# A change to a kernel

A Trainium2 kernel in raw Bass. Each change is traced through the code before it is run; then its result is given, and at the end why.

## The inputs

The reference program's inputs, by name, type and shape:

~~~text
x: float32 [4, 1024, 1024]
ctx_1024: float32 [4, 1024, 512]
g_xattn: float32 [1]
g_ffn: float32 [1]
L0_xattn_Wq: float32 [128, 512]
L0_xattn_bq: float32 [128]
L0_xattn_Wk: float32 [128, 512]
L0_xattn_bk: float32 [128]
L0_ffn_W: float32 [1024, 1024]
L0_ffn_b: float32 [1024]
L0_ffn_lora_A: float32 [8, 16, 1024]
L0_ffn_lora_B: float32 [8, 1024, 16]
L0_ffn_gate_w: float32 [8, 1024]
L0_ffn_gate_b: float32 [8]
~~~

## The kernel

This version passes the check below. Parts that the changes do not touch are left out, as marked.

~~~python
from contextlib import ExitStack
import concourse.bass as bass
from concourse import mybir
F32 = mybir.dt.float32
F32R = mybir.dt.float32r
F16 = mybir.dt.float16
U32 = mybir.dt.uint32
I32 = mybir.dt.int32
ALU = mybir.AluOpType
ACT = mybir.ActivationFunctionType
AX = mybir.AxisListType
RMAX = bass.bass_isa.ReduceOp.max
P = 128
BANK = 512
B, L, D = 4, 1024, 1024
N, C, DH = 1024, 512, 128
EX, R = 8, 16
ER = EX * R
EPS = 1e-5
TILES = L // P
STEPS = B * TILES
KD = D // P
KC = C // P
HB = BANK // P
# ... lines 25 to 27 left out
EXPONENT = 0x7F800000
GATE_LINKS = 11
SEGMENTS = [(0, 0, 2, "project", False), (0, 4, 2, "softmax", True),
# ... lines 31 to 40 stand in the diff
        if looped and n not in straight:
            with eng.Fori(0, pairs) as i:
                for u in range(2):
# ... lines 44 to 48 left out
def wait(eng, sem, value):
    if isinstance(value, int) and value <= 0:
        return
# ... lines 52 to 57 stand in the diff
                   gate_w, gate_b, out):
    x_tiles = x.rearrange("b (t p) d -> (b t) p d", p=P)
    out_tiles = out.rearrange("b (t p) d -> (b t) p d", p=P)
    ctx_pairs = ctx_tokens.rearrange("b (q t p) c -> (b q) p t c", p=P, t=2)
    PAIRS = B * N // (2 * P)
    with ExitStack() as stack:
        def sb(name, shape, dt):
            return stack.enter_context(nc.sbuf_tensor(name, shape, dt))
        def sem(name):
            return stack.enter_context(nc.semaphore(name))
        attnT = [sb(f"attnT{v}", [P, 2, KD, L], F16) for v in range(2)]
# ... lines 69 to 82 stand in the diff
        row_norm = sb("row_norm", [P, D], F32)
        row_split = sb("row_split", [P, 2, D], F16)
        out_row = sb("out_row", [P, D], F32)
# ... lines 86 to 89 left out
        bqk = sb("bqk", [P, 2], F32)
        g_in = sb("g_in", [P, 2], F32)
        tanh_g = sb("tanh_g", [P, 2], F32)
        bound_parts = sb("bound_parts", [P, 10], F32)
# ... lines 94 to 98 left out
        scale = sb("scale", [P, 2], F32)
# ... lines 100 to 119 left out
        gap = sb("gap", [P, 1], F32)
        gap_exp = sb("gap_exp", [P, 1], F32)
        gate_den = sb("gate_den", [P, 1], F32)
        gate_inv = sb("gate_inv", [P, 1], F32)
        gate_top = sb("gate_top", [P, 2], F32)
        gate_of = sb("gate_of", [P, 3, EX], F32)
# ... lines 126 to 146 stand in the diff
            name, at = PREP[n]
            ps = half(ps_t, n % 2)
            if name == "lora_b":
                return bT[:, part, at * BANK:(at + 1) * BANK], ps, 1.0
# ... lines 151 to 162 stand in the diff
        first_ctx_loaded = [sem(f"first_ctx_loaded{n}") for n in range(4)]
        ctx_loaded, lora_b_loaded = sem("ctx_loaded"), sem("lora_b_loaded")
        x_loaded = [sem(f"x_loaded{u}") for u in range(2)]
        out_stored = sem("out_stored")
        consts_ready, ident_zero, ident_ready, bias_row_ready = map(sem, (
            "consts_ready", "ident_zero", "ident_ready", "bias_row_ready"))
# ... lines 169 to 178 stand in the diff
        probs_t = [sem(f"probs_t{v}") for v in range(2)]
        x_hi, x_lo, x_t = map(sem, ("x_hi", "x_lo", "x_t"))
        x1_hi, x1_lo, x1_t = map(sem, ("x1_hi", "x1_lo", "x1_t"))
        attn_ready, x1_half, ffn_ready, out_half = map(sem, (
            "attn_ready", "x1_half", "ffn_ready", "out_half"))
        ln_sem = {k: [sem(f"{k}_{w}") for w in ("bn_ready", "mv_ready", "var_ready", "rstd_ready",
# ... lines 185 to 187 left out
        ga_ready, ga_copied, gate_chain, gap_ready, gap_exp_ready, h_ready, h_t, h_hi, h_lo = map(
# ... lines 189 to 192 left out
        def _(sp):
            def pass_when(ready, n):
                wait(sp, ready, n)
                sp.sem_inc(sp_passed, 1)
            def transpose_halves(dst, src, hi_ready, lo_ready, n, done):
                for part, ready in enumerate((hi_ready, lo_ready)):
                    pass_when(ready, n)
                    sp.dma_start_transpose(dst(part), src[:, part, :]).then_inc(done, 16)
# ... lines 201 to 206 stand in the diff
            sp.dma_start(wqk_in[:, 1, :], Wk).then_inc(wqk_loaded, 16)
            for pair in range(4):
                sp.dma_start(first_ctx[pair], ctx_pairs[pair]).then_inc(first_ctx_loaded[pair], 16)
            for n, v in enumerate((bq, bk)):
                sp.dma_start(bqk[:, n:n + 1], v.rearrange("(p a) -> p a", a=1)) \
                    .then_inc(small_loaded, 16)
# ... lines 213 to 221 left out
            sp.dma_start(gate_bias[:], gate_b.partition_broadcast(P)).then_inc(bias_loaded, 16)
            sp.dma_start(bias_row[:], bias.partition_broadcast(P)).then_inc(bias_loaded, 16)
            sp.wait_ge(wqk_t, 2)
            for t in range(TILES):
                sp.dma_start(lora_b_in[:, t], lora_B.rearrange("e (t p) r -> t p e r", p=P)[t]) \
# ... lines 227 to 239 stand in the diff
                if kind == "softmax":
                    probs_out(j, 0, probs_split, (b + 1) % 2, col)
                pair = 4 * (b + 1) + 2 * i + u
# ... lines 243 to 251 stand in the diff
                if kind == "softmax":
                    probs_out(j + 1, 1, probs_split, (b + 1) % 2, col + 1)
# ... lines 254 to 256 left out
            sp.wait_ge(out_half, 2 * STEPS - 2)
# ... lines 258 to 264 left out
        def _(pool):
# ... lines 266 to 276 left out
            def rsqrt(k, n):
                _, _, var, rstd = ln[k]
# ... lines 279 to 284 stand in the diff
            pool.tensor_scalar(bias_row[:], bias_row[:], tanh_g[:, 1:2], 1.0, ALU.mult, ALU.mult) \
                .then_inc(bias_row_ready, 1)
# ... lines 287 to 296 stand in the diff
        @block.scalar
        def _(act):
# ... lines 299 to 315 stand in the diff
                act.activation(row, ps[:], ACT.Exp, bias=neg_max[:, v:v + 1],
                               accum_out=row_sum[:, v:v + 1]).then_inc(exp_ready, 1)
            def probs_out(j, v, row, split, *t_before):
                act.wait_ge(inv_ready, j + 1)
                if t_before:
                    wait(act, *t_before)
                act.activation(split[:, 0, :], row, ACT.Copy, scale=inv_sum[:, v:v + 1]) \
                    .then_inc(probs_hi, 1)
            def norm_out(k, n, t_before, hi):
# ... lines 325 to 378 stand in the diff
                j = TILES * (b + 1) + 4 * i + 2 * u
# ... lines 380 to 414 stand in the diff
            def lo_out(dst, hi, src, ready, n, done, scale=1.0):
# ... lines 416 to 437 stand in the diff
                dve.tensor_reduce(neg_max[:, v:v + 1], ps[:], AX.X, ALU.max, negate=True) \
                    .then_inc(max_ready, 1)
            def inv_row_sum(j, v):
                dve.wait_ge(exp_ready, j + 1)
                dve.tensor_scalar(sum_scaled[:, v:v + 1], row_sum[:, v:v + 1], 1.0 / PROB_SCALE,
                                  None, ALU.mult).then_inc(sum_ready, 1)
                dve.wait_ge(sum_ready, j + 1)
                dve.reciprocal(inv_sum[:, v:v + 1], sum_scaled[:, v:v + 1]).then_inc(inv_ready, 1)
            def probs_out(j, v, row, split):
                lo_out(split[:, 1, :], split[:, 0, :], row, probs_hi, j + 1, probs_lo,
                       scale=inv_sum[:, v:v + 1])
            def ln_bn(k, src, h):
                dve.bn_stats(ln[k][0][:, 6 * h:6 * h + 6], half(src, h)).then_inc(ln_sem[k][0], 1)
            def ln_var(k, n):
                bn, mv, var, _ = ln[k]
# ... lines 453 to 458 left out
            def ln_norm(k, n, src):
                _, mv, _, rstd = ln[k]
# ... lines 461 to 463 left out
            def norm_out(n, hi, lo):
                dve.wait_ge(hi, n + 1)
                dve.tensor_tensor(row_split[:, 1, :], row_norm[:], row_split[:, 0, :],
                                  ALU.subtract).then_inc(lo, 1)
# ... lines 468 to 488 left out
            def gates(s):
# ... lines 490 to 525 left out
                wait(dve, h_t, s)
                dve.tensor_tensor(h_row[:].rearrange("p (e r) -> p e r", e=EX),
                                  ga[:, 0:ER].rearrange("p (e r) -> p e r", e=EX),
                                  gate_of[:, 2, :].unsqueeze(2).to_broadcast([P, EX, R]),
                                  ALU.mult).then_inc(h_ready, 1)
# ... lines 531 to 545 stand in the diff
                dve.tensor_copy(bound[:, 1:2], bound_parts[:, 8:9]).then_inc(scales_ready, 1)
                dve.wait_ge(scales_ready, 2)
                dve.tensor_tensor(bound[0:EX, 1:2], bound_parts[0:EX, 8:9], bound_parts[0:EX, 9:10],
                                  ALU.max).then_inc(dve_bound, 1)
            def weight_scales():
# ... lines 551 to 565 left out
                dve.tensor_scalar(logit_coef[:], pow2[:, 1:2], 1.0 / (NORM_SCALE * W_TOP), None,
                                  ALU.mult).then_inc(scales_ready, 1)
                dve.tensor_scalar(lora_coef[:], pow2[:, 1:2], inv_pow2[:, 0:1], None, ALU.mult) \
                    .then_inc(scales_ready, 1)
                dve.tensor_scalar(scale[:], inv_pow2[:], W_TOP, None, ALU.mult) \
                    .then_inc(scales_ready, 1)
                dve.wait_ge(scales_ready, 10)
# ... lines 573 to 620 stand in the diff
                    q_split(j, 0, col)
                    q_split(j + 1, 1, col + 1)
# ... lines 623 to 628 left out
                    ln_var("x", s + 1)
                if kind == "softmax":
# ... lines 631 to 653 stand in the diff
                    inv_row_sum(j + 1, 1)
                    probs_out(j + 1, 1, exp_row[:], probs_split)
# ... lines 656 to 662 stand in the diff
            h_out(STEPS - 1)
            finish(STEPS - 1, 1)
        @block.tensor
        def _(pe):
            PASSES = ((0, 0), (0, 1), (1, 0))
            def product(ps, lhs, rhs, first, last):
                for n, (a, c) in enumerate(PASSES):
                    mm = pe.matmul(ps, lhs(a), rhs(c), start=first and n == 0,
                                   stop=last and n == len(PASSES) - 1)
                return mm
            def transposes(h, blocks):
# ... lines 674 to 681 stand in the diff
                for k in ks:
                    product(half(ps_ffn, h), lambda a: x1T[u][:, a, k, :],
                            lambda c: wT[:, c, k, h * BANK:(h + 1) * BANK], k == 0, False)
            def gate_products(s, u):
                pe.wait_ge(x1_t, 32 * s + 32)
                wait(pe, out_half, 2 * s)
                for k in range(KD):
                    mm = product(ps_ffn[:, BANK:BANK + ER + EX], lambda a: x1T[u][:, a, k, :],
                                 lambda c: agT[:, c, k, :], k == 0, k == KD - 1)
                mm.then_inc(ga_ready, 1)
            def gated_transpose(s):
                pe.wait_ge(h_ready, s + 1)
                pe.transpose(ps_ffn[:, BANK:BANK + ER], h_row[:], ident[:]).then_inc(h_t, 1)
            def lora(h):
# ... lines 696 to 734 stand in the diff
            for n in range(2):
                transposes(n, [wqk_in[:, n, k * P:(k + 1) * P] for k in range(KC)]) \
                    .then_inc(wqk_t, 1)
            for f in range(TILES):
                if f % 2 == 0:
                    pe.wait_ge(first_ctx_loaded[f // 2], 16)
                if f < 2:
# ... lines 742 to 783 stand in the diff
                            pe.wait_ge(k_lo, 2 * (b + 2))
                            pe.wait_ge(q_copied, 2 * (b + 2))
                        pe.wait_ge(exp_ready, j - 1)
                        scores(j, 0, ps_score)
# ... lines 788 to 795 stand in the diff
                            ctx_transpose(ctx_in[:, v, :], half(ps_t, v))
# ... lines 797 to 823 stand in the diff
                    linear(1 - u, 0, range(1, KD))
                if kind == "project" and u == 1:
                    wait(pe, exp_ready, TILES * (b + 1))
# ... lines 827 to 837 stand in the diff
            gate_products(STEPS - 1, 1)
            pe.wait_ge(out_half, 2 * STEPS - 3)
            linear(1, 0, range(KD))
            gated_transpose(STEPS - 1)
            pe.wait_ge(h_lo, STEPS)
# ... lines 843 to 849 left out
def kernel(**inputs):
# ... lines 851 to 856 left out
    for name in _INS:
        a = _np.ascontiguousarray(inputs[name])
        arrays[f"in_{name}_dram"] = a
        args.append(nc.dram_tensor(f"in_{name}_dram", a.shape, _mybir.dt.from_np(a.dtype),
                                   kind="ExternalInput").ap())
# ... lines 862 to 867 left out
~~~

## The check

Each version is built for the chip and then run in the instruction-level simulator with its race detector on. The run must end, and the outputs must be finite and agree with the reference within bounds. A version can fail by a data race, a semaphore race, a deadlock, NaN or inf, wrong values, a read of memory that it has not written, or a refusal by the build. The simulator fills memory that was never written with NaN and refuses most reads of bytes that still belong to an earlier tile. The race detector takes semaphore waits and drains, with what follows from them, as order. Queue order serves between TensorE's matmuls and transposes, except in the row-tile case below; on another engine it does not order a compute instruction's write after an earlier compute instruction's read, whatever the distance. It also counts as data races, when nothing orders them, two engines on one PSUM bank and 32-partition quadrant, reads included; two matmuls from different row tiles of one tiling mode into one bank and quadrant; and two Pool instructions in which different Q7 cores both read or both write the same 16 partitions, the cores being counted from each operand's start partition. A wait on an engine's compute instruction covers its earlier compute instructions. Most reads of SBUF or PSUM bytes last written under another tensor's name are refused, padding included.

## Change 1, to the kernel above

~~~diff
--- before.py
+++ after.py
@@ -31,10 +31,7 @@
             (1, 0, 2, "project", True), (1, 4, 2, "softmax", True),
             (2, 0, 2, "project", True), (2, 4, 2, "softmax", True),
             (3, 0, 3, None, True), (3, 6, 1, None, False)]
-PREP = ([("lora_b", 0), ("lora_b", 1), ("lora_a", 0), ("lora_a", 1), ("gate", 0)]
-        + [("w", n) for n in range(2 * TILES)])
-PREP_AT = {0: [(h, k) for h in range(2) for k in range(KD)], 1: [(0, k) for k in range(5)]}
-PREP_FIRST = {0: 0, 1: len(PREP_AT[0])}
+PREP = [("lora_b", 0), ("lora_b", 1), ("lora_a", 0), ("lora_a", 1), ("gate", 0)]
 def run_steps(eng, step, straight=()):
     for n, (b, first, pairs, kind, looped) in enumerate(SEGMENTS):
         base = TILES * b + first
@@ -52,6 +49,8 @@
     eng.wait_ge(sem, value)
 def at_least(s, n):
     return not isinstance(s, int) or s >= n
+def gates_early(s):
+    return at_least(s, 2)
 def has_next(s):
     return not (isinstance(s, int) and s + 1 >= STEPS)
 def flamingo_block(nc, x, ctx_tokens, g_xattn, g_ffn, Wq, bq, Wk, bk, W, bias, lora_A, lora_B,
@@ -69,14 +68,14 @@
         wT = sb("wT", [P, 2, KD, D], F16)
         agT = sb("agT", [P, 2, KD, ER + EX], F16)
         bT = sb("bT", [P, 2, D], F32R)
-        xT = sb("xT", [P, 2, KD, P], F16)
+        xT_tile = sb("xT", [P, 2, KD, P], F16)
         x1T = [sb(f"x1T{u}", [P, 2, KD, P], F16) for u in range(2)]
         ctxT = sb("ctxT", [P, 2, KC, BANK], F32R)
         wqkT = sb("wqkT", [P, 2, 2, KC, DH], F32R)
         kT = sb("kT", [P, 2, N], F32R)
         qT = sb("qT", [P, L], F32)
-        q_tile = [sb(f"q_tile{v}", [P, 2, P], F32R) for v in range(2)]
-        hT = sb("hT", [P, 2, P], F32R)
+        q_tile = sb("q_tile", [P, HB, 2, P], F32R)
+        hT = q_tile[:, 2]
         ctx_in = sb("ctx_in", [P, 2, C], F32)
         x_in = [sb(f"x_in{u}", [P, D], F32) for u in range(2)]
         x1 = [sb(f"x1_{u}", [P, D], F32) for u in range(2)]
@@ -126,21 +125,31 @@
         h_row = sb("h_row", [P, ER], F32)
         w_in = attnT[1][:].rearrange("p a k m -> p (a k m)").bitcast(F32) \
             .rearrange("p (t m) -> p t m", t=TILES)
+        w_split = [r.bitcast(F16).rearrange("p (a m) -> p a m", a=2) for r in
+                   [qT[:]] + [w_in[:, t, :] for t in range(TILES - 1)]]
+        w_junk = wT[:].rearrange("p a k m -> p (a k m)").bitcast(F32) \
+            .rearrange("p (t m) -> p t m", t=TILES)
         wqk_in = x1[0][:].rearrange("p (a c) -> p a c", a=2)
         lora_b_in = x1[0][:].rearrange("p (t e r) -> p t e r", t=TILES, e=EX)
         lora_a_in = x1[1]
         gate_in = x1T[0][:].rearrange("p a k l -> p (a k l)").bitcast(F32)
+        more_ctxT = bT[:].rearrange("p a (k n) -> p a k n", k=KC)
         first_ctx = [ctx_in[:]] + [t.rearrange("p (t c) -> p t c", t=2) for t in (
             exp_row[:], out_row[:],
             probs_split[:].rearrange("p a n -> p (a n)").bitcast(F32))]
         exp_rows = [exp_row[:], out_row[:]]
         probs_splits = [probs_split[:], x1T[1][:].rearrange("p a k l -> p a (k l)")]
+        second_xT = out_row[:].bitcast(F16).rearrange("p (a k l) -> p a k l", a=2, k=KD)
         ps_attn = stack.enter_context(nc.psum_tensor("ps_attn", [P, 2 * BANK], F32))
         ps_ffn = stack.enter_context(nc.psum_tensor("ps_ffn", [P, 2 * BANK], F32))
         ps_score = stack.enter_context(nc.psum_tensor("ps_score", [P, 2 * BANK], F32))
         ps_t = stack.enter_context(nc.psum_tensor("ps_t", [P, 2 * BANK], F32))
         def half(ps, h):
             return ps[:, h * BANK:(h + 1) * BANK]
+        def xT(s):
+            return second_xT if isinstance(s, int) and s == 1 else xT_tile
+        def first_ctx_at(f):
+            return (more_ctxT, f - HB) if f in (HB, HB + 1) else (ctxT[:], f % 6)
         def first_ps(f):
             return half((ps_t, ps_t, ps_ffn, ps_ffn)[f % 4], f % 2)
         def prep_parts(n, part):
@@ -151,12 +160,8 @@
             if name == "lora_a":
                 return (agT[:, part, HB * at:HB * at + HB, 0:ER],
                         ps.rearrange("p (k n) -> p k n", k=HB), scale[:, 1:2])
-            if name == "gate":
-                return (agT[:, part, :, ER:ER + EX],
-                        ps[:, 0:KD * EX].rearrange("p (k n) -> p k n", k=KD), scale[:, 1:2])
-            tile, h = at // 2, at % 2
-            return (wT[:, part, HB * h:HB * h + HB, tile * P:(tile + 1) * P],
-                    ps.rearrange("p (k n) -> p k n", k=HB), scale[:, 0:1])
+            return (agT[:, part, :, ER:ER + EX],
+                    ps[:, 0:KD * EX].rearrange("p (k n) -> p k n", k=KD), scale[:, 1:2])
         wqk_loaded, ab_loaded, small_loaded, bias_loaded = map(sem, (
             "wqk_loaded", "ab_loaded", "small_loaded", "bias_loaded"))
         w_loaded = [sem(f"w_loaded{n}") for n in range(TILES // 2)]
@@ -169,10 +174,13 @@
         tanh_ready, act_bound, dve_bound, bound_reduced, scales_ready = map(sem, (
             "tanh_ready", "act_bound", "dve_bound", "bound_reduced", "scales_ready"))
         wqk_t, wqk_hi, wqk_lo = map(sem, ("wqk_t", "wqk_hi", "wqk_lo"))
+        w_scaled, w_hi, w_lo = map(sem, ("w_scaled", "w_hi", "w_lo"))
+        w_t = [sem(f"w_t{n}") for n in range(3)]
         prep_t, prep_hi, prep_lo = map(sem, ("prep_t", "prep_hi", "prep_lo"))
         ctx_t, ctx_hi, ctx_lo = map(sem, ("ctx_t", "ctx_hi", "ctx_lo"))
         k_ready, q_ready, k_hi, k_lo, q_copied = map(sem, (
             "k_ready", "q_ready", "k_hi", "k_lo", "q_copied"))
+        first_q_lo = sem("first_q_lo")
         q_hi, q_lo, scores_ready, max_ready, exp_ready, sum_ready, inv_ready = map(sem, (
             "q_hi", "q_lo", "scores_ready", "max_ready", "exp_ready", "sum_ready", "inv_ready"))
         probs_hi, probs_lo = sem("probs_hi"), sem("probs_lo")
@@ -201,6 +209,11 @@
             def probs_out(j, v, src, par, col):
                 transpose_halves(lambda part: attnT[par][:, part, :, bass.ds(col * P, P)],
                                  src, probs_hi, probs_lo, j + 1, probs_t[v])
+            def weights(t):
+                transpose_halves(lambda part: wT[:, part, :, t * P:(t + 1) * P], w_split[t],
+                                 w_hi, w_lo, t + 1, w_t[(t > 0) + (t >= HB)])
+            def x_rows(s):
+                transpose_halves(lambda part: xT(s)[:, part], row_split, x_hi, x_lo, s + 1, x_t)
             def load_x(s, u):
                 sp.dma_start(x_in[u][:], x_tiles[s]).then_inc(x_loaded[u], 16)
             sp.dma_start(wqk_in[:, 0, :], Wq).then_inc(wqk_loaded, 16)
@@ -227,13 +240,26 @@
                     .then_inc(lora_b_loaded, 16)
             sp.wait_ge(ctx_t, 2)
             sp.dma_start(ctx_in[:], ctx_pairs[4]).then_inc(ctx_loaded, 16)
-            transpose_halves(lambda part: xT[:, part], row_split, x_hi, x_lo, 1, x_t)
-            with sp.Fori(0, TILES // 2) as i:
+            x_rows(0)
+            sp.wait_ge(q_ready, 2)
+            with sp.Fori(0, TILES // 2 - 2) as i:
                 for v in range(2):
                     probs_out(2 * i + v, v, probs_splits[v], 0, 2 * i + v)
+            for j in range(TILES - 4, TILES):
+                probs_out(j, j % 2, probs_splits[j % 2], 0, j)
+                if j % 2:
+                    weights((j - TILES + 4) // 2)
             def step(s, b, kind, i, u):
                 j = TILES * (b + 1) + 4 * i + 2 * u
                 col = 4 * i + 2 * u
+                first = isinstance(s, int) and s == 0
+                if first:
+                    x_rows(1)
+                    for t in range(2, 6):
+                        weights(t)
+                if isinstance(s, int) and s == 1:
+                    for t in range(6, TILES):
+                        weights(t)
                 if at_least(s, 2):
                     sp.wait_ge(out_half, 2 * s - 2)
                     sp.dma_start(out_tiles[s - 2], out_row[:]).then_inc(out_stored, 16)
@@ -243,9 +269,9 @@
                 if kind == "project" and not (isinstance(pair, int) and pair + 1 >= PAIRS):
                     sp.wait_ge(ctx_t, 2 * pair + 2)
                     sp.dma_start(ctx_in[:], ctx_pairs[pair + 1]).then_inc(ctx_loaded, 16)
-                if has_next(s):
+                if has_next(s) and not first:
                     pass_when(attn_ready, 2 * s + 2)
-                    transpose_halves(lambda part: xT[:, part], row_split, x_hi, x_lo, s + 2, x_t)
+                    x_rows(s + 1)
                 if not (isinstance(s, int) and s + 2 >= STEPS):
                     sp.wait_ge(x1_half, 2 * s + 2)
                     load_x(s + 2, u)
@@ -279,6 +305,15 @@
                 pool.wait_ge(ln_sem[k][2], n + 1)
                 pool.tensor_tensor(rstd[:], var[:], minus_half[:], ALU.pow) \
                     .then_inc(ln_sem[k][3], 1)
+            def w_rows(t):
+                pool.tensor_scalar(w_in[:, t, :], w_in[:, t, :], scale[:, 0:1], 1.0, ALU.mult,
+                                   ALU.mult).then_inc(w_scaled, 1)
+                pool.wait_ge(w_scaled, t + 1)
+                wait(pool, w_lo, t)
+                pool.tensor_copy(w_split[t][:, 0, :], w_in[:, t, :]).then_inc(w_hi, 1)
+                pool.wait_ge(w_hi, t + 1)
+                pool.tensor_tensor(w_split[t][:, 1, :], w_in[:, t, :], w_split[t][:, 0, :],
+                                   ALU.subtract).then_inc(w_lo, 1)
             rsqrt("x", 0)
             pool.wait_ge(tanh_ready, 1)
             pool.wait_ge(bias_loaded, 32)
@@ -287,10 +322,20 @@
             pool.wait_ge(dve_bound, 1)
             pool.partition_all_reduce(bound_all[:], bound[:], P, RMAX).then_inc(bound_reduced, 1)
             pool.wait_ge(bias_row_ready, 1)
+            pool.wait_ge(scales_ready, 10)
+            pool.wait_ge(act_bound, 10)
+            for t in range(5):
+                w_rows(t)
             def step(s, b, kind, i, u):
+                first = isinstance(s, int) and s == 0
                 if has_next(s):
                     rsqrt("x", s + 1)
+                if first:
+                    w_rows(5)
                 rsqrt("x1", s)
+                if first:
+                    for t in range(6, TILES):
+                        w_rows(t)
                 pool.wait_ge(ln_sem["x1"][4], s + 1)
                 pool.tensor_tensor(x1[u][:], x1[u][:], bias_row[:], ALU.add).then_inc(x1_biased, 1)
             run_steps(pool, step)
@@ -299,17 +344,22 @@
             def hi_out(dst, src, ready, n, done, scale=1.0):
                 act.wait_ge(ready, n)
                 act.activation(dst, src, ACT.Copy, scale=scale).then_inc(done, 1)
-            def ctx_tile(f, ps, at):
+            def ctx_tile(f, ps, at, ctxT=ctxT):
                 hi_out(ctxT[:, 0, :, at * P:at * P + P], ps.rearrange("p (k n) -> p k n", k=KC),
                        ctx_t, f + 1, ctx_hi)
             def k_out(g, i, ps):
                 act.wait_ge(k_ready, g + 1)
-                act.activation(kT[:, 0, bass.ds(i * BANK, BANK)], half(ps, 0), ACT.Identity,
+                act.activation(kT[:, 0, bass.ds(i * BANK, BANK)], ps, ACT.Identity,
                                bias=bqk[:, 1:2]).then_inc(k_hi, 1)
             def q_out(g, i, ps):
                 act.wait_ge(q_ready, g + 1)
-                act.activation(qT[:, bass.ds(i * BANK, BANK)], half(ps, 1), ACT.Identity,
+                act.activation(qT[:, bass.ds(i * BANK, BANK)], ps, ACT.Identity,
                                bias=bqk[:, 0:1]).then_inc(q_copied, 1)
+            def first_q_out(i, ps):
+                act.wait_ge(q_ready, i + 1)
+                wait(act, scores_ready, HB * i)
+                act.activation(q_tile[:, :, 0, :], ps.rearrange("p (t n) -> p t n", t=HB),
+                               ACT.Identity, bias=bqk[:, 0:1]).then_inc(q_copied, 1)
             def exp(j, v, ps, row, lo_before):
                 act.wait_ge(max_ready, j + 1)
                 wait(act, probs_lo, lo_before)
@@ -325,54 +375,57 @@
                 act.wait_ge(ln_sem[k][4], n + 1)
                 wait(act, *t_before)
                 act.activation(row_split[:, 0, :], row_norm[:], ACT.Copy).then_inc(hi, 1)
-            def prep(s, h):
-                for (at_h, _), (n, job) in zip(PREP_AT[s], list(enumerate(PREP))[PREP_FIRST[s]:]):
-                    if at_h == h:
-                        dst, src, by = prep_parts(n, 0)
-                        hi_out(dst, src, prep_t, n + 1, prep_hi, scale=by)
+            def gate_exp(s):
+                act.wait_ge(gap_ready, s + 1)
+                act.activation(gap_exp[:], gap[:], ACT.Exp).then_inc(gap_exp_ready, 1)
+            def prep():
+                for n in range(len(PREP)):
+                    dst, src, by = prep_parts(n, 0)
+                    hi_out(dst, src, prep_t, n + 1, prep_hi, scale=by)
+            def bound_rows(at, rows, count=P):
+                wait(act, act_bound, at - TILES + 1)
+                act.activation(w_junk[0:count, at % TILES, :], rows, ACT.Abs,
+                               accum_out=bound_parts[0:count, at:at + 1]).then_inc(act_bound, 1)
+            def bound_w(t):
+                act.wait_ge(w_loaded[t // 2], 16)
+                bound_rows(t, w_in[:, t, :])
             for n in range(2):
                 hi_out(wqkT[:, n, 0], half(ps_t, n).rearrange("p (k d) -> p k d", k=KC),
                        wqk_t, n + 1, wqk_hi)
+            def first_ctx_tile(f):
+                ctx, at = first_ctx_at(f)
+                ctx_tile(f, first_ps(f), at, ctx)
+            for f in range(6):
+                first_ctx_tile(f)
             act.wait_ge(small_loaded, 16 * 4)
             act.activation(tanh_g[:], g_in[:], ACT.Tanh).then_inc(tanh_ready, 1)
-            for f in range(TILES // 2):
-                ctx_tile(f, first_ps(f), f)
+            first_q_out(0, half(ps_attn, 1))
+            bound_w(0)
             norm_out("x", 0, (x_t, 0), x_hi)
-            k_out(0, 0, ps_score)
-            q_out(0, 0, ps_score)
-            for f in range(TILES // 2, TILES):
-                ctx_tile(f, first_ps(f), f - TILES // 2)
-            k_out(1, 1, ps_attn)
-            q_out(1, 1, ps_attn)
-            def bound_w(t, n):
-                act.wait_ge(act_bound, n)
-                act.activation(ps_attn[:], w_in[:, t, :], ACT.Abs,
-                               accum_out=bound_parts[:, bass.ds(t, 1)]).then_inc(act_bound, 1)
-            act.wait_ge(ab_loaded, 16 * 2)
-            act.wait_ge(k_lo, 2)
-            act.wait_ge(q_copied, 2)
-            act.activation(ps_attn[:], lora_a_in[:], ACT.Abs, accum_out=bound_parts[:, 8:9]) \
-                .then_inc(act_bound, 1)
-            act.wait_ge(act_bound, 1)
-            act.activation(ps_attn[0:EX, :], gate_in[0:EX, :], ACT.Abs,
-                           accum_out=bound_parts[0:EX, 9:10]).then_inc(act_bound, 1)
-            for n in range(TILES // 2):
-                act.wait_ge(w_loaded[n], 16)
-            exp(0, 0, ps_score, exp_rows[0], 0)
-            bound_w(0, 2)
-            probs_out(0, 0, exp_rows[0], probs_splits[0])
-            exp(1, 1, ps_ffn, exp_rows[1], 0)
-            bound_w(1, 3)
-            def first_softmax(i):
-                for v, ps in ((0, ps_score), (1, ps_ffn)):
-                    j = 2 * i + v
+            act.wait_ge(k_ready, 1)
+            for f in range(6, TILES):
+                first_ctx_tile(f)
+            k_out(0, 0, half(ps_attn, 0))
+            for t in range(1, 4):
+                bound_w(t)
+            k_out(1, 1, half(ps_t, 0))
+            for t in range(4, 6):
+                bound_w(t)
+            for j in range(TILES):
+                v = j % 2
+                if j:
                     probs_out(j - 1, 1 - v, exp_rows[1 - v], probs_splits[1 - v],
-                              probs_t[1 - v], 32 * (i - 1 + v))
-                    exp(j, v, ps, exp_rows[v], j - 1)
-                    bound_w(j, j + 2)
-            first_softmax(1)
-            with act.Fori(2, TILES // 2) as i:
-                first_softmax(i)
+                              probs_t[1 - v], 32 * ((j - 1) // 2))
+                exp(j, v, (ps_score, ps_ffn)[v], exp_rows[v], j - 1)
+                if j < 2:
+                    bound_w(6 + j)
+                elif j == 2:
+                    act.wait_ge(ab_loaded, 16 * 2)
+                    bound_rows(8, lora_a_in[:])
+                elif j == 3:
+                    bound_rows(9, gate_in[0:EX, :], EX)
+                if j == 2:
+                    first_q_out(1, half(ps_t, 1))
             probs_out(TILES - 1, 1, exp_rows[1], probs_splits[1],
                       probs_t[1], 32 * (TILES // 2 - 1))
             def step(s, b, kind, i, u):
@@ -380,35 +433,33 @@
                 pair = TILES // 2 * (b + 1) + 2 * i + u
                 if isinstance(s, int) and s == 0:
                     act.wait_ge(scales_ready, 10)
-                if isinstance(s, int) and s in PREP_AT:
-                    prep(s, 0)
                 if kind == "softmax":
                     exp(j, 0, ps_score, exp_row[:], j)
                 if has_next(s):
                     norm_out("x", s + 1, (x1_t, 32 * s), x_hi)
                 if kind == "softmax":
                     probs_out(j, 0, exp_row[:], probs_split, probs_t[1], 32 * pair)
-                if at_least(s, 1):
-                    act.wait_ge(gap_ready, s)
-                    act.activation(gap_exp[:], gap[:], ACT.Exp).then_inc(gap_exp_ready, 1)
+                if gates_early(s):
+                    gate_exp(s - 1)
                 if kind == "softmax":
                     exp(j + 1, 1, ps_t, exp_row[:], j + 1)
-                if isinstance(s, int) and s in PREP_AT:
-                    prep(s, 1)
+                if isinstance(s, int) and s == 0:
+                    prep()
                 if kind == "project":
                     for v in range(2):
                         ctx_tile(j + v, half(ps_t, v), 2 * u + v)
+                if at_least(s, 1) and not gates_early(s):
+                    gate_exp(s - 1)
                 if at_least(s, 1):
                     hi_out(hT[:, 0, :], ps_ffn[:, BANK:BANK + ER], h_t, s, h_hi)
                 if kind == "softmax":
                     probs_out(j + 1, 1, exp_row[:], probs_split, probs_t[0], 32 * (pair + 1))
                 norm_out("x1", s, (x_t, 32 * (s + 2) if has_next(s) else 0), x1_hi)
                 if kind == "project" and u == 1:
-                    k_out(2 * (b + 1) + i, i, ps_score)
-                    q_out(2 * (b + 1) + i, i, ps_score)
+                    k_out(2 * (b + 1) + i, i, half(ps_score, 0))
+                    q_out(2 * (b + 1) + i, i, half(ps_score, 1))
             run_steps(act, step)
-            act.wait_ge(gap_ready, STEPS)
-            act.activation(gap_exp[:], gap[:], ACT.Exp).then_inc(gap_exp_ready, 1)
+            gate_exp(STEPS - 1)
             hi_out(hT[:, 0, :], ps_ffn[:, BANK:BANK + ER], h_t, STEPS, h_hi)
         @block.vector
         def _(dve):
@@ -416,22 +467,28 @@
                 dve.wait_ge(ready, n)
                 dve.scalar_tensor_tensor(out=dst, in0=src, scalar=scale, in1=hi, op0=ALU.mult,
                                          op1=ALU.subtract).then_inc(done, 1)
-            def ctx_tile(f, ps, at):
+            def ctx_tile(f, ps, at, ctxT=ctxT):
                 cols = slice(at * P, at * P + P)
                 lo_out(ctxT[:, 1, :, cols], ctxT[:, 0, :, cols].bitcast(F32),
                        ps.rearrange("p (k n) -> p k n", k=KC), ctx_hi, f + 1, ctx_lo)
             def k_out(g, i, ps):
                 cols = bass.ds(i * BANK, BANK)
                 dve.wait_ge(k_hi, g + 1)
-                dve.scalar_tensor_tensor(out=kT[:, 1, cols], in0=half(ps, 0),
+                dve.scalar_tensor_tensor(out=kT[:, 1, cols], in0=ps,
                                          scalar=bqk[:, 1:2], in1=kT[:, 0, cols].bitcast(F32),
                                          op0=ALU.add, op1=ALU.subtract).then_inc(k_lo, 1)
+            def first_q_out(i, ps):
+                dve.wait_ge(q_copied, i + 1)
+                dve.scalar_tensor_tensor(out=q_tile[:, :, 1, :],
+                                         in0=ps.rearrange("p (t n) -> p t n", t=HB),
+                                         scalar=bqk[:, 0:1], in1=q_tile[:, :, 0, :].bitcast(F32),
+                                         op0=ALU.add, op1=ALU.subtract).then_inc(first_q_lo, 1)
             def q_split(j, v, col):
                 wait(dve, scores_ready, j - 1)
                 src = qT[:, bass.ds(col * P, P)]
-                dve.tensor_copy(q_tile[v][:, 0, :], src).then_inc(q_hi, 1)
-                dve.wait_ge(q_hi, j + 1)
-                dve.tensor_tensor(q_tile[v][:, 1, :], src, q_tile[v][:, 0, :].bitcast(F32),
+                dve.tensor_copy(q_tile[:, v, 0, :], src).then_inc(q_hi, 1)
+                dve.wait_ge(q_hi, j + 1 - TILES)
+                dve.tensor_tensor(q_tile[:, v, 1, :], src, q_tile[:, v, 0, :].bitcast(F32),
                                   ALU.subtract).then_inc(q_lo, 1)
             def row_max(j, v, ps):
                 dve.wait_ge(scores_ready, j + 1)
@@ -531,15 +588,14 @@
             def h_out(s):
                 lo_out(hT[:, 1, :], hT[:, 0, :].bitcast(F32), ps_ffn[:, BANK:BANK + ER],
                        h_hi, s + 1, h_lo)
-            def prep(s, h):
-                for (at_h, _), (n, job) in zip(PREP_AT[s], list(enumerate(PREP))[PREP_FIRST[s]:]):
-                    if at_h == h:
-                        dst, src, by = prep_parts(n, 1)
-                        hi = prep_parts(n, 0)[0]
-                        lo_out(dst, hi.bitcast(F32) if PREP[n][0] == "lora_b" else hi, src,
-                               prep_hi, n + 1, prep_lo, scale=by)
+            def prep():
+                for n, (name, _) in enumerate(PREP):
+                    dst, src, by = prep_parts(n, 1)
+                    hi = prep_parts(n, 0)[0]
+                    lo_out(dst, hi.bitcast(F32) if name == "lora_b" else hi, src,
+                           prep_hi, n + 1, prep_lo, scale=by)
             def weight_scales_first():
-                dve.wait_ge(act_bound, 2 + TILES)
+                dve.wait_ge(act_bound, 10)
                 dve.wait_ge(consts_ready, 4)
                 dve.tensor_reduce(bound[:, 0:1], bound_parts[:, 0:8], AX.X, ALU.max) \
                     .then_inc(scales_ready, 1)
@@ -573,48 +629,39 @@
             for n in range(2):
                 lo_out(wqkT[:, n, 1], wqkT[:, n, 0].bitcast(F32),
                        half(ps_t, n).rearrange("p (k d) -> p k d", k=KC), wqk_hi, n + 1, wqk_lo)
-            for f in range(TILES // 2):
-                ctx_tile(f, first_ps(f), f)
+            def first_ctx_tile(f):
+                ctx, at = first_ctx_at(f)
+                ctx_tile(f, first_ps(f), at, ctx)
+            for f in range(6):
+                first_ctx_tile(f)
             x_stats(0, 0, 1)
+            dve.wait_ge(small_loaded, 16 * 4)
+            first_q_out(0, half(ps_attn, 1))
             ln_norm("x", 0, x_in[0])
-            dve.wait_ge(small_loaded, 16 * 4)
             norm_out(0, x_hi, x_lo)
-            k_out(0, 0, ps_score)
-            dve.wait_ge(q_copied, 1)
-            for j in range(2):
-                q_split(j, j, j)
-            for f in range(TILES // 2, TILES):
-                ctx_tile(f, first_ps(f), f - TILES // 2)
-            k_out(1, 1, ps_attn)
-            dve.wait_ge(q_copied, 2)
-            row_max(0, 0, ps_score)
-            q_split(2, 0, 2)
-            inv_row_sum(0, 0)
-            row_max(1, 1, ps_ffn)
-            probs_out(0, 0, exp_rows[0], probs_splits[0])
-            with dve.Fori(1, TILES // 2 - 1) as i:
-                for v, ps in ((0, ps_score), (1, ps_ffn)):
-                    j = 2 * i + v
-                    q_split(j + 1, 1 - v, j + 1)
+            for f in range(6, TILES):
+                first_ctx_tile(f)
+            k_out(0, 0, half(ps_attn, 0))
+            k_out(1, 1, half(ps_t, 0))
+            for j in range(TILES):
+                v = j % 2
+                if j:
                     inv_row_sum(j - 1, 1 - v)
-                    row_max(j, v, ps)
+                row_max(j, v, (ps_score, ps_ffn)[v])
+                if j == 4:
+                    weight_scales_first()
+                if j == 5:
+                    weight_scales()
+                if j:
                     probs_out(j - 1, 1 - v, exp_rows[1 - v], probs_splits[1 - v])
-            for j, ps in ((TILES - 2, ps_score), (TILES - 1, ps_ffn)):
-                if j + 1 < TILES:
-                    q_split(j + 1, 1, j + 1)
-                inv_row_sum(j - 1, (j - 1) % 2)
-                row_max(j, j % 2, ps)
-                probs_out(j - 1, (j - 1) % 2, exp_rows[(j - 1) % 2], probs_splits[(j - 1) % 2])
+                if j == 2:
+                    first_q_out(1, half(ps_t, 1))
             inv_row_sum(TILES - 1, 1)
-            weight_scales_first()
             probs_out(TILES - 1, 1, exp_rows[1], probs_splits[1])
-            weight_scales()
             def step(s, b, kind, i, u):
                 j = TILES * (b + 1) + 4 * i + 2 * u
                 col = 4 * i + 2 * u
-                preparing = isinstance(s, int) and s in PREP_AT
-                if preparing:
-                    prep(s, 0)
+                first = isinstance(s, int) and s == 0
                 if kind == "softmax":
                     if u == 0:
                         dve.wait_ge(q_copied, 2 * (b + 2))
@@ -631,23 +678,29 @@
                     row_max(j, 0, ps_score)
                 if has_next(s):
                     ln_norm("x", s + 1, x_in[1 - u])
+                if first:
+                    norm_out(s + 1, x_hi, x_lo)
+                    prep()
                 residual(s, u, 0)
                 if kind == "softmax":
                     inv_row_sum(j, 0)
                     row_max(j + 1, 1, ps_t)
-                if at_least(s, 1):
+                if gates_early(s):
                     gates(s - 1)
-                if has_next(s):
+                if has_next(s) and not first:
                     norm_out(s + 1, x_hi, x_lo)
                 if kind == "softmax":
                     probs_out(j, 0, exp_row[:], probs_split)
-                if preparing:
-                    prep(s, 1)
-                if kind == "project":
+                if kind == "project" and not first:
                     for v in range(2):
                         ctx_tile(j + v, half(ps_t, v), 2 * u + v)
                 residual(s, u, 1)
                 ln_var("x1", s)
+                if first:
+                    for v in range(2):
+                        ctx_tile(j + v, half(ps_t, v), 2 * u + v)
+                if at_least(s, 1) and not gates_early(s):
+                    gates(s - 1)
                 if at_least(s, 1):
                     h_out(s - 1)
                 if kind == "softmax":
@@ -656,7 +709,7 @@
                 ln_norm("x1", s, x1[u])
                 norm_out(s, x1_hi, x1_lo)
                 if kind == "project" and u == 1:
-                    k_out(2 * (b + 1) + i, i, ps_score)
+                    k_out(2 * (b + 1) + i, i, half(ps_score, 0))
             run_steps(dve, step)
             finish(STEPS - 2, 0)
             gates(STEPS - 1)
@@ -674,8 +727,8 @@
                 for n, src in enumerate(blocks):
                     mm = pe.transpose(ps_t[:, h * BANK + n * P:h * BANK + (n + 1) * P], src, ident[:])
                 return mm
-            def attend(h, par, k):
-                return product(half(ps_attn, h), lambda a: xT[:, a, k, :],
+            def attend(s, h, par, k):
+                return product(half(ps_attn, h), lambda a: xT(s)[:, a, k, :],
                                lambda c: attnT[par][:, c, k, h * BANK:(h + 1) * BANK],
                                k == 0, k == KD - 1)
             def linear(u, h, ks):
@@ -696,39 +749,46 @@
                 product(half(ps_ffn, h), lambda a: hT[:, a, :],
                         lambda c: bT[:, c, h * BANK:(h + 1) * BANK], False, True) \
                     .then_inc(ffn_ready, 1)
-            def scores(j, v, ps):
-                pe.wait_ge(q_lo, j + 1)
+            def scores(j, v, ps, first=False):
+                if first:
+                    pe.wait_ge(first_q_lo, j // HB + 1)
+                else:
+                    pe.wait_ge(q_lo, j + 1 - TILES)
                 for h in range(2):
-                    mm = product(half(ps, h), lambda a: q_tile[v][:, a, :],
+                    mm = product(half(ps, h),
+                                 lambda a: q_tile[:, j % HB if first else v, a, :],
                                  lambda c: kT[:, c, h * BANK:(h + 1) * BANK], True, True)
                 mm.then_inc(scores_ready, 1)
             def ctx_transpose(src, ps):
                 for n in range(KC):
                     mm = pe.transpose(ps[:, n * P:(n + 1) * P], src[:, n * P:(n + 1) * P], ident[:])
                 mm.then_inc(ctx_t, 1)
-            def project(which, ps):
+            def project(which, ps, part=None):
+                ctx = (ctxT[:], more_ctxT, ctxT[:, :, :, 0:BANK // 2])[
+                    0 if part is None else 1 + part]
+                if part is not None:
+                    ps = ps[:, part * BANK // 2:(part + 1) * BANK // 2]
                 for k in range(KC):
-                    mm = product(half(ps, 1 - which), lambda a: wqkT[:, which, a, k, :],
-                                 lambda c: ctxT[:, c, k, :], k == 0, k == KC - 1)
-                mm.then_inc((q_ready, k_ready)[which], 1)
-            def prep_job(n, free):
+                    mm = product(ps, lambda a: wqkT[:, which, a, k, :],
+                                 lambda c: ctx[:, c, k, :], k == 0, k == KC - 1)
+                if part != 0:
+                    mm.then_inc((q_ready, k_ready)[which], 1)
+            def prep_job(n):
                 name, at = PREP[n]
-                free()
+                if n >= 2:
+                    pe.wait_ge(prep_lo, n - 1)
                 if name == "lora_b":
+                    pe.wait_ge(lora_b_loaded, 16 * TILES)
                     mm = transposes(n % 2, [lora_b_in[:, HB * at + t].rearrange("p e r -> p (e r)")
                                             for t in range(HB)])
                 elif name == "lora_a":
                     mm = transposes(n % 2, [lora_a_in[:, (HB * at + k) * P:(HB * at + k + 1) * P]
                                             for k in range(HB)])
-                elif name == "gate":
+                else:
                     for k in range(KD):
                         at = n % 2 * BANK + k * EX
                         mm = pe.transpose(ps_t[:, at:at + EX], gate_in[0:EX, k * P:(k + 1) * P],
                                           ident[0:EX, 0:EX])
-                else:
-                    tile, h = at // 2, at % 2
-                    mm = transposes(n % 2, [w_in[:, tile, (HB * h + k) * P:(HB * h + k + 1) * P]
-                                            for k in range(HB)])
                 mm.then_inc(prep_t, 1)
             pe.wait_ge(ident_ready, 1)
             pe.wait_ge(wqk_loaded, 32)
@@ -742,42 +802,34 @@
                     pe.wait_ge(wqk_lo, f + 1)
                 wait(pe, ctx_lo, f - 3)
                 ctx_transpose(first_ctx[f // 2][:, f % 2, :], first_ps(f))
-                if f == TILES // 2 - 1:
-                    pe.wait_ge(ctx_lo, TILES // 2)
-                    project(1, ps_score)
-                    project(0, ps_score)
+            pe.wait_ge(ctx_lo, HB)
+            project(0, half(ps_attn, 1))
+            project(1, half(ps_attn, 0))
+            pe.wait_ge(ctx_lo, 6)
+            project(1, half(ps_t, 0), part=0)
             pe.wait_ge(ctx_lo, TILES)
-            project(1, ps_attn)
-            project(0, ps_attn)
+            project(1, half(ps_t, 0), part=1)
             pe.wait_ge(k_lo, 2)
-            scores(0, 0, ps_score)
-            scores(1, 1, ps_ffn)
-            with pe.Fori(1, TILES // 2) as i:
-                for v, ps in ((0, ps_score), (1, ps_ffn)):
-                    pe.wait_ge(exp_ready, 2 * i + v - 1)
-                    scores(2 * i + v, v, ps)
+            for j in range(TILES):
+                wait(pe, exp_ready, j - 1)
+                scores(j, j % 2, (ps_score, ps_ffn)[j % 2], first=True)
+                if j == 1:
+                    for part in range(2):
+                        project(0, half(ps_t, 1), part)
             def step(s, b, kind, i, u):
-                preparing = isinstance(s, int) and s in PREP_AT
+                first, second = (isinstance(s, int) and s == n for n in range(2))
                 j = TILES * (b + 1) + 4 * i + 2 * u
                 g = 2 * (b + 1) + i
                 par = b % 2
                 def attend_half(h, between=None):
                     for k in range(KD):
-                        mm = attend(h, par, k)
+                        mm = attend(s, h, par, k)
                         if k == KD - 1:
                             mm.then_inc(attn_ready, 1)
                         if k == KD // 2 - 1 and between:
                             between()
-                        if preparing and (h, k) in PREP_AT[s]:
-                            n = PREP_FIRST[s] + PREP_AT[s].index((h, k))
-                            prep_job(n, lambda: prep_free(n))
-                def prep_free(n):
-                    if n == 0:
-                        pe.wait_ge(lora_b_loaded, 16 * TILES)
-                    elif n >= 2:
-                        pe.wait_ge(prep_lo, n - 1)
-                    if s == 1 and n < PREP_FIRST[1] + 2:
-                        pe.wait_ge(ctx_lo, TILES + 2)
+                        if first and h == 1 and k < len(PREP):
+                            prep_job(k)
                 def first_scores():
                     if kind == "softmax":
                         if u == 0:
@@ -788,8 +840,8 @@
                 def ctx_pair():
                     if kind == "project":
                         pe.wait_ge(ctx_loaded, 16 * (4 * (b + 1) + 2 * i + u - 3))
-                        if preparing:
-                            pe.wait_ge(prep_lo, PREP_FIRST[s] + len(PREP_AT[s]))
+                        if first:
+                            pe.wait_ge(prep_lo, len(PREP))
                         wait(pe, exp_ready, TILES * (b + 1) if b else 0)
                         pe.wait_ge(ctx_lo, j)
                         for v in range(2):
@@ -797,27 +849,29 @@
                 pe.wait_ge(x_t, 32 * s + 32)
                 if u == 0:
                     for done in probs_t:
-                        pe.wait_ge(done, 32 * (TILES // 2) * (b + 1))
+                        pe.wait_ge(done, 16 * HB if first
+                                   else 32 * (TILES // 2) * (b + 1))
                 wait(pe, x1_half, 2 * s - 1)
-                if isinstance(s, int) and s == 0:
-                    pe.wait_ge(act_bound, TILES + 2)
                 attend_half(0, first_scores)
                 if kind == "softmax":
                     if u == 0:
                         pe.wait_ge(ctx_lo, TILES * (b + 2))
                     pe.wait_ge(exp_ready, j)
                     scores(j + 1, 1, ps_t)
-                if at_least(s, 1):
-                    if isinstance(s, int) and s == 1:
-                        pe.wait_ge(prep_lo, 5)
+                if at_least(s, 2):
                     gate_products(s - 1, 1 - u)
                 wait(pe, x1_half, 2 * s)
-                attend_half(1, None if preparing else ctx_pair)
-                if preparing:
+                if first:
+                    for done in probs_t:
+                        pe.wait_ge(done, 32 * HB)
+                attend_half(1, None if first else ctx_pair)
+                if first:
                     ctx_pair()
+                if second:
+                    gate_products(0, 0)
+                    for n in range(2):
+                        pe.wait_ge(w_t[n], (32, 32 * (HB - 1))[n])
                 if at_least(s, 1):
-                    if isinstance(s, int) and s == 1:
-                        pe.wait_ge(prep_lo, len(PREP))
                     wait(pe, out_half, 2 * s - 3)
                     linear(1 - u, 0, range(1))
                     gated_transpose(s - 1)
@@ -827,11 +881,13 @@
                     wait(pe, k_lo, g)
                     wait(pe, q_copied, g)
                     pe.wait_ge(ctx_lo, 4 * g + 4)
-                    project(1, ps_score)
-                    project(0, ps_score)
+                    project(1, half(ps_score, 0))
+                    project(0, half(ps_score, 1))
                 if at_least(s, 1):
                     pe.wait_ge(h_lo, s)
                     lora(0)
+                    if second:
+                        pe.wait_ge(w_t[2], 32 * HB)
                     linear(1 - u, 1, range(KD))
                     lora(1)
             run_steps(pe, step)
~~~

### Trace

1. The diff in order.
 - PREP shrinks to five jobs; `gates_early` is added.
 - `xT_tile`; `q_tile` becomes [P,4,2,P] with `hT = q_tile[:, 2]`.
 - Views: `w_split` (qT and w_in), `w_junk` (wT), `more_ctxT` (bT), `second_xT` (out_row).
 - Semaphores `w_scaled`, `w_hi`, `w_lo`, `w_t[3]`, `first_q_lo`.
 - SP: `weights`, `x_rows`, a `q_ready` wait, and `x_rows(1)` without the `attn_ready` wait.
 - Pool: `w_rows`.
 - ACT and DVE: q written straight into `q_tile`, bounds into `w_junk`, the first softmax unrolled, `prep()` placed later in step 0.
 - PE: project in parts, five prep jobs in half 1, `gate_products(0, 0)` late, `w_t` waits, the `act_bound` wait removed.

2. Context tiles: f=0..3 use ctxT columns 0..511, f=4,5 use bT, f=6,7 use ctxT columns 0..255 again. Could tile 6 overwrite data that project still reads? ACT runs `act.wait_ge(k_ready, 1)` first, and that PE increment follows both full projects. DVE follows through `ctx_hi`. Part 0 reads bT after `ctx_lo` 6; part 1 reads ctxT[0:256] after 8. Each part is a closed group in its own columns, so the second start clears only bits. The counts are q_ready 2 and k_ready 2, as before.

3. Deadlock in the opening: PE tile 7 needs `ctx_lo` 4. ACT and DVE produce six tiles before waiting on a project, and the first project needs four. `first_q_out(1)` on ACT at j=2 needs `scores_ready` 4; scores(3) needs exp_ready 2 and first_q_lo 1, both already reached. scores(4) then needs first_q_lo 2, given by DVE at j=2 after q_copied 2. There is no cycle.

4. Softmax buffers: exp(j) waits `probs_lo` j-1, covering the DVE read of j-2. PE waits exp_ready j-1 before reusing a score bank. For j=4, probs_out waits probs_t[0] at 64, so two transposes for different j never share that semaphore in flight. PE's 64 before attend half 0 means tiles 0..3, exactly columns 0..511; 128 comes before half 1.

5. Bounds: the junk slot is `at % TILES`; at=8 waits act_bound 1 and at=9 waits 2. The total is 10, met by DVE at j=4 after ACT's j=3 work. Pool waits scales_ready 10 and act_bound 10 before touching w_in, and ACT had waited on all four w_loaded.

6. Weights: w_rows(t) writes w_split[t] over w_in[:, t-1]. Is row t-1 still being read? `wait(pool, w_lo, t)` closes it. w_split[0] is qT; q_out first writes qT in step 1 after q_ready 3, and PE waits w_t[0]=32 before that project. Linear half 0 needs t=0..3, covered by w_t[0] 32 and w_t[1] 96; half 1 waits w_t[2] 128. Those are full totals, so no partial count can satisfy them.

7. Prep: PE waits prep_lo n-1 before each bank reuse, and ctx_pair waits 5. The lost act_bound wait is replaced for lora_a and gate_in by probs_t 128, whose source increments follow ACT's ab_loaded wait. DVE does prep before residual(0,0,0), so lora_b_in in x1[0] survives. PE's prep needs only x1_half 0, so there is no cycle. bT is rewritten after prep_t, behind every more_ctxT read.

8. hT shares q_tile slot 2; its first writer waits h_t 1, after all first scores. Later q_split uses slots 0 and 1 only, with q_hi and q_lo rebased by 8 on both sides.

9. second_xT: could x_rows(1) overwrite exp_rows[1] while it is being read? ACT and DVE finish probs_out(7) before x_hi 2 and x_lo 2. The next out_row writer in the printed flow follows ffn_ready of step 1, after attend(1).

10. row_split is used by x_rows(0) as a DMA source, and step 0 rewrites it for row 1. What orders that write after the DMA's read? ACT calls `norm_out("x", s + 1, (x1_t, 32 * s), x_hi)`; at s=0 the value is 0 and `wait` returns at once. The old ACT ran `prep(s, 0)` before it, and prep_t came from PE after `pe.wait_ge(x_t, 32 * s + 32)`. That call is gone from this place; the new `prep()` stands after norm_out.

11. Other chains for step 10: ACT waits scales_ready 10 and the x norm semaphore. DVE's ln_norm("x", 1) now runs with no prep before it, and the printed lines before it in the step wait on nothing derived from x_t. PE's x_t wait reaches ACT through prep_t, later. DVE's `norm_out(s + 1, ...)` waits only x_hi, so the lo half is exposed too. SP issues x_rows(0) and goes on without waiting x_t; removing the attn_ready wait changes when the next DMA starts, not when ACT writes.

12. ACT did wait on probs_t of later transposes from SP. The Trainium skill's DMA page says completion is not FIFO per issuing engine and that the dependable order is the DMA's own completion semaphore. The check likewise counts semaphore waits. Inside ln_norm and at the step's start a few lines are left out; the printed lines give no x_t wait.

13. For later s, norm_out("x1", s) waits x_t 32*(s+2) while there is a next step (in the last one ACT waits h_t, behind PE's x1_t wait) and norm_out("x", s+1) waits x1_t 32*s, so only this first reuse is open. In time, x_rows(0) is long finished, so values should stay right; the exposure is to the race detector.

14. Weighing: deadlock, counts, banks and aliases close. The leading forecast is a data race on row_split between x_rows(0)'s read and the step 0 writes by ACT and DVE. A detector that derives order from the later SP transposes' completions would let it pass.

Verdict before the run: it fails with a data race (chance of passing: 42 in 100).

### Result

The version passed the check.

## Why change 1 passed

A near version failed with a data race:

~~~text
RaceCondition: Single-core race (core 0)
WRITE(x1_0) without proper synchronization with prior op READ(x1_0) which is PE instruction #188, but this WRITE is only synchronized with PE instructions through #184.
Prior Instruction I-4604 :  PE Matmult wait:S[lora_b_loaded]>=128 out=[dt.float32@ps_t_set:[[1024, 128], [1, 128]]] in=[dt.float32@ident_set:[[128, 128], [1, 128]], dt.float32@x1_0_set:[[1024, 128], [1, 128]]] start_tensor_calc=True stop_tensor_calc=True is_transpose=True tile_size=(128, 128) tile_position=(0, 0) 
[cut]
~~~

From that version to this one:

~~~diff
--- before.py
+++ after.py
@@ -679,4 +679,7 @@
                 if has_next(s):
                     ln_norm("x", s + 1, x_in[1 - u])
+                if first:
+                    norm_out(s + 1, x_hi, x_lo)
+                    prep()
                 residual(s, u, 0)
                 if kind == "softmax":
@@ -685,10 +688,8 @@
                 if gates_early(s):
                     gates(s - 1)
-                if has_next(s):
+                if has_next(s) and not first:
                     norm_out(s + 1, x_hi, x_lo)
                 if kind == "softmax":
                     probs_out(j, 0, exp_row[:], probs_split)
-                if first:
-                    prep()
                 if kind == "project" and not first:
                     for v in range(2):
~~~

The tightest place is `x1[0]`. `lora_b_in` is a view of it, and PE jobs 0 and 1 transpose that view inside attend half 1 of step 0. `residual(s, u, 0)` in the same step writes `x1[0]` for half 0.

In this version DVE calls `prep()` before `residual(s, u, 0)`. Its `lo_out` calls wait `prep_hi` 1 to 5. ACT raises those after `prep_t` 1 to 5, and PE attaches each `prep_t` to the last transpose of a job. So every read of `lora_b_in` has completed before the write. No cycle forms: PE's half 1 waits `x1_half` at 0, which returns at once, and `probs_t` at 128, from the first softmax; ACT's `prep()` waits only `prep_t`, after its earlier `norm_out`.

The near version had `prep()` after `residual(s, u, 0)`. The message shows a WRITE of `x1_0` ordered with PE only through #184, while #188 is a transpose with `wait:S[lora_b_loaded]>=128`, the wait in `prep_job`. Likely #184 ends half 0, the three products of k=0 follow, and #188 is the first transpose; the message does not name the write's instruction.

The rule comes from the check and the message: a write on another engine needs a semaphore chain from the earlier read.

The trace in hindsight. Step 7 visited the decisive place and closed it rightly. Step 10's facts hold. The error is in steps 11 to 14, which made `row_split` a race. Step 12 saw that ACT had waited on `probs_t` of transposes that SP issued after `x_rows(0)`, then dismissed it with "completion is not FIFO per issuing engine".

The check says that a wait on an engine's compute instruction covers its earlier compute instructions, but SP's transposes are DMAs. ACT's last `probs_out` waits `probs_t[1]` at 96, the full count of transposes that SP issued after `x_rows(0)`, which likely orders the read before the new write; the run shows only that no race was reported.

The quoted page also says that when a later descriptor of one queue on one SDMA engine completes, an earlier one has finished reading. The hazard here is a write after a read, and both transposes take a [128, 1024] source, so likely the same engines; the chip was not run. Its FIFO warning concerns DMAs using different numbers of engines, and writes. The run reported no race, so step 11's "the lo half is exposed too" and step 13's "only this first reuse is open" are false under the check, as is step 14's forecast.

To carry over. When a scratch view of a reused tile feeds another engine's transposes, find the tile's next writer and check that the wait chain from the last transpose stands before it in the writer's own order. Before calling a reused DMA source a race, also count waits for the full count of later DMAs of the same queue on the same SDMA engines: by the quoted page the earlier one has then finished reading.
